# A change to a kernel

A Trainium2 kernel in Tile for eight cores. Each change is traced through the code before it is run; then its result is given, and at the end why.

## The inputs

From the reference program:

~~~python
kernel_name = 'mk_xattn_ffn_d2_seqx_r4_950988'
~~~

The reference program's inputs, by name, type and shape, before any split over the cores:

~~~text
x: bfloat16 [2, 1024, 256]
ctx_768: bfloat16 [2, 64, 192]
L0_xattn_Wq: bfloat16 [256, 256]
L0_xattn_bq: bfloat16 [256]
L0_xattn_Wk: bfloat16 [192, 256]
L0_xattn_bk: bfloat16 [256]
L0_xattn_Wv: bfloat16 [192, 256]
L0_xattn_bv: bfloat16 [256]
L0_xattn_W1: bfloat16 [256, 512]
L0_xattn_b1: bfloat16 [512]
L0_xattn_W2: bfloat16 [512, 256]
L0_xattn_b2: bfloat16 [256]
L0_ffn_wi: bfloat16 [1024, 256]
L0_ffn_bi: bfloat16 [1024]
L0_ffn_wo: bfloat16 [256, 1024]
L0_ffn_bo: bfloat16 [256]
L0_ffn_lora_A: bfloat16 [8, 16, 256]
L0_ffn_lora_B: bfloat16 [8, 1024, 16]
L0_ffn_gate_w: bfloat16 [8, 256]
L0_ffn_gate_b: bfloat16 [8]
L1_xattn_Wq: bfloat16 [256, 256]
L1_xattn_bq: bfloat16 [256]
L1_xattn_Wk: bfloat16 [192, 256]
L1_xattn_bk: bfloat16 [256]
L1_xattn_Wv: bfloat16 [192, 256]
L1_xattn_bv: bfloat16 [256]
L1_ffn_weight: bfloat16 [256, 256]
L1_ffn_disha: bfloat16 [64, 256]
~~~

## The kernel

This version passes the check below.

~~~python
import concourse.tile as tile
from concourse import mybir
import concourse.bass as bass
from concourse.libnrt import PhysicalAddress, get_dma_mask_from_physical, logical_to_physical_core_id
ACTF = mybir.ActivationFunctionType
ALU = mybir.AluOpType
AX = mybir.AxisListType
BF = mybir.dt.bfloat16
F32 = mybir.dt.float32
EPS = 1e-5
ORDER = (
    "xcp.0.1.s mx.0.0 v0 v0c.s S.0.1 qm.1 qc.1.s mx.0.1 sc_.0.0 sc_.0.1 mT.0 mTc.0.v ws wsub.v S.1.0 mx.1.0 S.1.1 pr.0.0 "
    "ex.0.0 pr.0.1 pa sc_.1.1 ex.0.1 mx.1.1 mT.1 pv.0 mTc.1.v rd_.0 o_.0 pac.s pb sc_.1.0 pr.1.0 otr.0 ex.1.0 pbc.v pr.1.1 "
    "ex.1.1 wem oc.0.v h.0.0 h.0.1 wec.v sndA sndB hr.0.0.v hr.0.1.s pv.1 rd_.1 o_.1 kv kvc yb.0 y.0 x1c.0.s otr.1 oc.1.v "
    "yb.1 bn.1.0 xtr.1.0 xcp.1.0.v h.1.0 ag_.1.0 rstd.1.0 h.1.1 g.0 im.0.0 hr.1.0.s sdt.0 hr.1.1.v gl.0 ta.0 im.0.1 tb.0.0 "
    "y.1 sdc.0.s ib.0.0 ib.0.1 x1c.1.s tb.0.1 vsa.0.g vse.0 xtr.1.1 ltr.0 bn.1.1 ag_.1.1 rstd.1.1 am xcp.1.1.v lc.0.s vsb.0 "
    "g.1 gl.1 ta.1 tb.1.0 im.1.1 il.0.0.0 tb.1.1 vsa.1.g as_ r1.0.0.s sdt.1 asb il.0.1.0 r1.0.1.s im.1.0 il.0.0.1 ltr.1 "
    "il.0.1.1 sdc.1.v ib.1.0 zb.0 vse.1 r2.0.0 lc.1.s il.1.0.0 r1.1.0.s r2.0.1 z.0.0 z.0.1 il.1.1.0 ib.1.1 vsb.1 il.1.0.1 "
    "x2_.0 bn.2.0 r1.1.1.s cm r2.1.0 xb.0 cc_.s xtr.2.0 il.1.1.1 vt xcp.2.0.s ag_.2.0 rstd.2.0 r2.1.1 zb.1 sm.0 sa.0 se.0 "
    "z.1.0 z.1.1 wm.0 x2_.1 bn.2.1 vcm ag_.2.1 vtc.s pn.0.g xtr.2.1 vcc.s wu.2 xcp.2.1.v ptr.0 ptc.0.v sm.1 rstd.2.1 sa.1 "
    "se.1 om.0 wu.4 bn.3.0 x3c.0.s xb.1 ag_.3.0 rstd.3.0 pn.1.v ptr.1 ptc.1.v res_.0 wm.1 om.1 bn.3.1 ag_.3.1 rstd.3.1 "
    "x3c.1.v res_.1 wu.1 wu.3 wu.0 wu.5 "
)
def input_shard_spec():
    eight = ("core_a", "core_b", "hbm")
    return {
        "x": ("core_a", ("core_b", "hbm"), None),
        "ctx_768": ("core_a", None, None),
        "L0_ffn_wi": (eight, None),
        "L0_ffn_wo": (None, eight),
        "L0_ffn_lora_A": (eight, None, None),
        "L0_ffn_lora_B": (None, eight, None),
        "L0_ffn_gate_w": (eight, None),
        "L1_ffn_weight": (eight, None),
        "L1_ffn_disha": (None, eight),
        "L1_xattn_Wq": (eight, None),
    }
def kernel(tc, ins, outs):
    nc = tc.nc
    out = outs[0]
    sy, sc, gp, ve = nc.sync, nc.scalar, nc.gpsimd, nc.vector
    with (
        tc.sbuf_pool(name="const", bufs=1) as cp,
        tc.sbuf_pool(name="work", bufs=1) as wp,
        tc.psum_pool(name="ps", bufs=1) as pp,
    ):
        pid = nc.sync.partition_id()
        wallA = wp.tile([128, 8, 290], BF, name="wallA")
        wallB = wp.tile([128, 8, 512], BF, name="wallB")
        every = [wp.tile([128, 8, 256], BF, name="every%d" % t) for t in range(2)]
        pieces = ((0, 0, 64), (0, 64, 128), (1, 0, 48), (1, 48, 96), (1, 96, 128))
        with tc.collective(replica_groups=[list(range(8))], shared_outs=[e[:] for e in every] + [wallA[:], wallB[:]], sems=len(pieces) + 2) as cc:
            with tc.manual_schedule(engines=None):
                res = body(tc, ins, cp, wp, pp, cc, wallA, wallB)
            for arm in tc.SwitchCoreId([mybir.EngineType.Pool], n=128):
                rank = arm.logical % 8
                if rank == 0:
                    cc.wait_entry_barrier(synchronizes=[e[:] for e in every])
                    for sem, (t, lo, hi) in zip(cc.sems[2:], pieces):
                        cc.wait_inc(sem, 3 * 16 + 4 * 8, acquire=[every[t][lo:hi]])
                    continue
                pa = PhysicalAddress.from_phys(logical_to_physical_core_id(arm.logical - rank, arm.node_id_4), node_id=arm.node_id_4)
                mask = get_dma_mask_from_physical(arm.pa.phys, pa.phys)
                for sem, (t, lo, hi) in zip(cc.sems[2:], pieces):
                    cc.remote_dma(every[t][lo:hi, rank, :], res[t][lo:hi, :], remote_sem=sem, pid=pa.pnc, routing_id=pa.rid, dma_engine_mask=mask)
        with tc.If(pid == 0):
            outv = out.rearrange("b (q t p) d -> t p (b q) d", p=128, t=2)
            for t, lo, hi in pieces:
                if lo == 0:
                    sy.dma_start(out=outv[t][:, 0, :], in_=res[t][:])
                sy.dma_start(out=outv[t][lo:hi, 1:8, :], in_=every[t][lo:hi, 1:8, :])
def body(tc, ins, cp, wp, pp, cc, wallA, wallB):
    nc = tc.nc
    sy, sc, gp, ve = nc.sync, nc.scalar, nc.gpsimd, nc.vector
    sc.preload_act_table_set("natural_log_exp_and_others")
    def wide():
        return pp.tile([128, 512], F32, name="wide", tag="wide", bufs=4)
    def rot():
        return pp.tile([128, 512], F32, name="rot", tag="rot", bufs=4)
    def trp():
        return pp.tile([128, 8, 128], BF, name="trp", tag="rot", bufs=4)
    def load(eng, shape, src, name):
        t = cp.tile(shape, BF, name=name)
        eng.dma_start(out=t[:], in_=src if isinstance(src, bass.AP) else src[:, :])
        return t
    def mm(o, l, r, start, stop):
        nc.tensor.matmul(o, lhsT=l, rhs=r, start=start, stop=stop)
    def macc(o, l, r, start=False):
        nc.tensor.matmul(o, lhsT=l, rhs=r, start=start, stop=True, skip_group_check=True)
    def flat(ap):
        return ap.rearrange("p a b -> p (a b)")
    def flat2(t):
        return t[:].rearrange("p j i d -> p (j i d)")
    def copy(eng, o, i):
        if eng is sc:
            sc.copy(out=o, in_=i)
        else:
            eng.tensor_copy(o, i)
    def zero(eng, ap):
        eng.memset(ap.bitcast(F32), 0.0)
    ident = cp.tile([128, 128], BF, name="ident")
    zero(ve, ident[:])
    gp.affine_select(out=ident[:], in_=ident[:], compare_op=ALU.not_equal, fill=1.0, base=0, pattern=[[-1, 128]], channel_multiplier=1)
    def tr(o, i):
        k = i.shape[0]
        nc.tensor.transpose(o, i, ident[0:k, 0:k])
    x_sb = cp.tile([128, 2, 256], BF, name="x_sb")
    sy.dma_start(out=x_sb[:, 0, :], in_=ins["x"][0][0:128, :])
    ctx = load(sc, [64, 192], ins["ctx_768"][0], "ctx")
    wk = load(sy, [96, 2, 256], ins["L0_xattn_Wk"].rearrange("(c p) h -> p c h", p=96), "wk")
    sy.dma_start(out=x_sb[:, 1, :], in_=ins["x"][0][128:256, :])
    row = {}
    def rowtile(eng, names):
        t = cp.tile([128, sum(n for _, n in names)], BF, name="rows_" + names[0][0])
        zero(eng, t[:])
        o = 0
        for k, n in names:
            row[k] = t[:, o:o + n]
            o += n
    def rowload(eng, k, full, n):
        eng.dma_start(out=row[k][0:1, :], in_=ins[full].rearrange("(o d) -> o d", o=1))
    ones = cp.tile([128, 256], BF, name="ones")
    ve.memset(ones[:, 0:128], 1.0)
    rowtile(ve, [("bk", 256), ("bq", 256)])
    rowtile(ve, [("bv", 256)])
    rowload(sc, "bk", "L0_xattn_bk", 256)
    wq = load(sy, [128, 2, 256], ins["L0_xattn_Wq"].rearrange("(c p) h -> p c h", p=128), "wq")
    wis = load(sy, [128, 256], ins["L0_ffn_wi"], "wis")
    las = cp.tile([17, 256], BF, name="las")
    sy.dma_start(out=las[0:16, :], in_=ins["L0_ffn_lora_A"][0])
    sy.dma_start(out=las[16:17, :], in_=ins["L0_ffn_gate_w"][:, :])
    wv = load(sy, [96, 2, 256], ins["L0_xattn_Wv"].rearrange("(c p) h -> p c h", p=96), "wv")
    b1c, b1f = cp.tile([128, 4], BF, name="b1c"), cp.tile([128, 4], F32, name="b1f")
    wgt = load(sy, [32, 256], ins["L1_ffn_weight"], "wgt")
    wos = load(sy, [128, 2, 128], ins["L0_ffn_wo"].rearrange("(c p) f -> p c f", p=128), "wos")
    lbs = load(sy, [128, 8, 16], ins["L0_ffn_lora_B"].rearrange("e p r -> p e r"), "lbs")
    dis = cp.tile([128, 32], BF, name="dis")
    zero(gp, dis[:])
    sy.dma_start(out=dis[0:64, :], in_=ins["L1_ffn_disha"][:, :])
    wq1 = cp.tile([128, 256], BF, name="wq1")
    zero(gp, wq1[:])
    sy.dma_start(out=wq1[0:32, :], in_=ins["L1_xattn_Wq"][:, :])
    w1 = load(sy, [128, 2, 512], ins["L0_xattn_W1"].rearrange("(c p) h -> p c h", p=128), "w1")
    w2 = load(sy, [128, 4, 256], ins["L0_xattn_W2"].rearrange("(c p) h -> p c h", p=128), "w2")
    sy.dma_start(out=b1c[:], in_=ins["L0_xattn_b1"].rearrange("(f p) -> p f", p=128))
    bkv = cp.tile([128, 3, 2], BF, name="bkv")
    sy.dma_start(out=bkv[:, 0, :], in_=ins["L1_xattn_bk"].rearrange("(j p) -> p j", p=128))
    wk1 = load(sy, [96, 2, 256], ins["L1_xattn_Wk"].rearrange("(c p) h -> p c h", p=96), "wk1")
    sy.dma_start(out=bkv[:, 1, :], in_=ins["L1_xattn_bv"].rearrange("(j p) -> p j", p=128))
    wv1 = load(sy, [96, 2, 256], ins["L1_xattn_Wv"].rearrange("(c p) h -> p c h", p=96), "wv1")
    sy.dma_start(out=bkv[:, 2, :], in_=ins["L1_xattn_bq"].rearrange("(j p) -> p j", p=128))
    gbr = cp.tile([128, 8], BF, name="gbr")
    sy.dma_start(out=gbr[:], in_=ins["L0_ffn_gate_b"].rearrange("(o d) -> o d", o=1).to_broadcast([128, 8]))
    cpow = cp.tile([128, 2], F32, name="cpow")
    epst = cp.tile([128, 1], F32, name="epst")
    ve.memset(epst[:], EPS)
    vaug = cp.tile([128, 8, 34], BF, name="vaug")
    zero(ve, flat(vaug[:]))
    ve.memset(vaug[0:64, :, 32:33], 1.0)
    ve.memset(vaug[64:128, :, 33:34], 1.0)
    rowtile(ve, [("bi", 1024)])
    kmask = cp.tile([128, 8], BF, name="kmask")
    ve.tensor_reduce(out=kmask[:], in_=ident[:].rearrange("p (h d) -> p h d", d=16), axis=AX.X, op=ALU.max)
    sel = cp.tile([128, 16, 64], BF, name="sel")
    sc.copy(out=sel[:], in_=ident[:, 0:16].unsqueeze(2).to_broadcast([128, 16, 64]))
    wtile = wide()
    def warm(k, n=128):
        for _ in range(k):
            mm(wtile[:, 0:n], ones[:, 0:128], ident[:, 0:n], True, True)
    ctxT = cp.tile([96, 2, 2, 64], BF, name="ctxT")
    kblk = [cp.tile([128, 8, 64], BF, name="kblk%d" % j) for j in range(2)]
    kT = cp.tile([128, 2, 64], BF, name="kT")
    def ctx_t():
        ps = trp()
        for c in range(2):
            tr(ps[0:96, c, 0:64], ctx[:, c * 96:(c + 1) * 96])
        copy(sc, ctxT[:], ps[0:96, 0:2, 0:64].unsqueeze(2).to_broadcast([96, 2, 2, 64]))
    kps = {}
    def key_bias():
        kps[0] = rot()
        for j in range(2):
            macc(kps[0][:, j * 64:(j + 1) * 64], row["bk"][:, j * 128:(j + 1) * 128], ones[:, 0:64], j == 0)
    def key_mm():
        for j in range(2):
            for c in range(2):
                macc(kps[0][:, j * 64:(j + 1) * 64], wk[:, c, j * 128:(j + 1) * 128], ctxT[:, c, 0, :])
        sc.mul(out=flat(kT[:]), in_=kps[0][:, 0:128], mul=0.25)
    def k_blk(j, eng):
        eng.tensor_tensor(out=kblk[j][:], in0=kT[:, j, :].unsqueeze(1).to_broadcast([128, 8, 64]), in1=kmask[:].unsqueeze(2).to_broadcast([128, 8, 64]), op=ALU.mult)
    def two(shape, name, dt=BF):
        return [wp.tile(shape, dt, name="%s_%d" % (name, t)) for t in range(2)]
    xn0 = two([128, 256], "xn0")
    xT0, xT1, xT2 = (two([128, 2, 128], n) for n in ("xT0", "xT1", "xT2"))
    qT, nm, nmT = two([128, 2, 128], "qT"), two([128, 128], "nm"), two([128, 128], "nmT")
    for t in range(2):
        zero(ve, nmT[t][:])
    sd, sdT = two([128, 128], "sd"), two([128, 128], "sdT")
    P = two([128, 8, 128], "P")
    rd, o_sb, oT = two([128, 8, 2], "rd", F32), two([128, 8, 2, 16], "o"), two([128, 2, 128], "oT")
    hT = [two([128, 2, 128], "hT%d" % t) for t in range(2)]
    x1, x2, x3, res = (two([128, 256], n) for n in ("x1", "x2", "x3", "res"))
    st, ag, rs = ([two(s, n + str(i), F32) for i in range(4)] for s, n in (([128, 6], "st"), ([128, 2], "ag"), ([128, 1], "rs")))
    m8, d8, e8, vs = two([128, 8], "m8", F32), two([128, 8], "d8", F32), two([128, 11], "e8", F32), two([128, 1], "vs", F32)
    gate = two([128, 8], "gate", F32)
    ix, ixf = two([128, 8], "ix", mybir.dt.uint32), two([128, 2], "ixf", F32)
    tm, tmT = two([128, 2, 128], "tm"), two([128, 2, 128], "tmT")
    H1, H = ([two([128, 4, 128], n + str(i)) for i in range(2)] for n in ("H1", "H"))
    s1, n1, p1, pT = two([128, 64], "s1", F32), two([128, 3], "n1", F32), two([128, 64], "p1", F32), two([128, 128], "pT")
    ln, pn1 = two([128, 1], "ln", F32), two([128, 128], "pn1")
    steps = {}
    def step(fn):
        steps[fn.__name__] = fn
        return fn
    ps = {}
    def tr_into(tag, key, srcs, alloc=None):
        ps[key] = (alloc or trp)()
        for c, src in enumerate(srcs):
            tr(ps[key][0:src.shape[1], c, 0:src.shape[0]], src)
    def halves(ap):
        return [ap[:, c * 128:(c + 1) * 128] for c in range(2)]
    def ln_rstd(i, t):
        sc.activation(out=ln[t][:], in_=ag[i][t][:, 1:2], func=ACTF.Ln, bias=epst[:])
        sc.activation(out=rs[i][t][:], in_=ln[t][:], func=ACTF.Exp, scale=-0.5)
    def normed(i, t, src, xn):
        ve.tensor_scalar(out=xn[t][:], in0=src, scalar1=ag[i][t][:, 0:1], scalar2=rs[i][t][:], op0=ALU.subtract, op1=ALU.mult)
    def XS(i, t):
        return x_sb[:, t, :] if i == 0 else ps["o", t][:, 0:256] if i == 3 else (x1, x2)[i - 1][t][:]
    XN, XT = {0: xn0}, {0: xT0, 1: xT1, 2: xT2}
    @step
    def bn(e, i, t):
        ve.bn_stats(out=st[i][t][:], in_=XS(i, t))
    @step
    def ag_(e, i, t):
        ve.bn_aggr(out=ag[i][t][:], in_=st[i][t][:])
    @step
    def rstd(e, i, t):
        if e is gp:
            gp.tensor_tensor(out=ln[t][:], in0=ag[i][t][:, 1:2], in1=epst[:], op=ALU.add)
            gp.tensor_tensor(out=rs[i][t][:], in0=ln[t][:], in1=cpow[:, 1:2], op=ALU.pow)
        else:
            ln_rstd(i, t)
        if i == 1:
            sc.activation(out=sd[t][:, 0:1], in_=ln[t][:], func=ACTF.Exp, scale=0.5)
    @step
    def sdt(e, t):
        tr_into("rot", ("sd", t), [sd[t][:]])
    @step
    def sdc(e, t):
        copy(e, sdT[t][0:1, :], ps["sd", t][0:1, 0, :])
    @step
    def norm(e, i, t):
        normed(i, t, XS(i, t), XN[i])
    @step
    def xtr(e, i, t):
        tr_into("rot", ("xt", i, t), halves((xn0, x1, x2)[i][t][:]))
    @step
    def xcp(e, i, t):
        copy(e, XT[i][t][:], ps["xt", i, t][:, 0:2, :])
    @step
    def qb(e, t):
        p = ps["q", t] = rot()
        for j in range(2):
            macc(p[:, j * 128:(j + 1) * 128], row["bq"][:, j * 128:(j + 1) * 128], ones[:, 0:128], j == 0)
    @step
    def qm(e, t):
        for j in range(2):
            for c in range(2):
                macc(ps["q", t][:, j * 128:(j + 1) * 128], wq[:, c, j * 128:(j + 1) * 128], xT0[t][:, c, :])
    @step
    def qc(e, t):
        copy(e, flat(qT[t][:]), ps["q", t][:, 0:256])
    @step
    def S(e, t, j):
        p = ps["S", t, j] = wide()
        mm(p[:], qT[t][:, j, :], flat(kblk[j][:]), True, True)
    @step
    def mx(e, t, j):
        ve.tensor_reduce(out=nm[t][:, j * 8:(j + 1) * 8], in_=ps["S", t, j][:].rearrange("p (h k) -> p h k", k=64), axis=AX.X, op=ALU.max, negate=True)
    @step
    def mT(e, t):
        tr_into("rot", ("mT", t), [nm[t][:]])
    @step
    def mTc(e, t):
        copy(e, nmT[t][0:16, :], ps["mT", t][0:16, 0, :])
    @step
    def sc_(e, t, j):
        p = ps["sT", t, j] = wide()
        for a in range(4):
            macc(p[:, a * 128:(a + 1) * 128], flat(kblk[j][:, 2 * a:2 * a + 2, :]), qT[t][:, j, :], a == 0)
    @step
    def pr(e, t, j):
        for a in range(4):
            jp = j * 4 + a
            macc(ps["sT", t, j][:, a * 128:(a + 1) * 128], flat(sel[:, 2 * jp:2 * jp + 2, :]), nmT[t][:])
    @step
    def ex(e, t, j):
        sc.activation(out=flat(P[t][:, 4 * j:4 * j + 4, :]), in_=ps["sT", t, j][:], func=ACTF.Exp)
    @step
    def pv(e, t):
        p = ps["pv", t] = rot()
        for jp in range(8):
            mm(p[:, jp * 34:(jp + 1) * 34], P[t][:, jp, :], vaug[:, jp, :], True, True)
    @step
    def rd_(e, t):
        ve.reciprocal(out=rd[t][:], in_=ps["pv", t][:, 0:272].rearrange("p (j c) -> p j c", c=34)[:, :, 32:34])
    @step
    def o_(e, t):
        v = ps["pv", t][:, 0:272].rearrange("p (j c) -> p j c", c=34)
        ve.tensor_tensor(out=o_sb[t][:], in0=v[:, :, 0:32].rearrange("p j (i d) -> p j i d", i=2), in1=rd[t][:].unsqueeze(3).to_broadcast([128, 8, 2, 16]), op=ALU.mult)
    @step
    def otr(e, t):
        tr_into("rot", ("ot", t), halves(flat2(o_sb[t])))
    @step
    def oc(e, t):
        copy(e, oT[t][:], ps["ot", t][:, 0:2, :])
    @step
    def h(e, t, k):
        ps["h", t, k] = wide()
        for f in range(2):
            for c in range(2):
                macc(ps["h", t, k][:, f * 128:(f + 1) * 128], w1[:, c, (2 * k + f) * 128:(2 * k + f + 1) * 128], oT[t][:, c, :], f == 0 and c == 0)
    def relu(e, o, i):
        if e is sc:
            sc.activation(out=o, in_=i, func=ACTF.Relu)
        else:
            ve.tensor_scalar(out=o, in0=i, scalar1=0.0, scalar2=None, op0=ALU.max)
    @step
    def hr(e, t, k):
        for f in (2 * k, 2 * k + 1):
            o, i = hT[t][k][:, f % 2, :], ps["h", t, k][:, (f % 2) * 128:(f % 2 + 1) * 128]
            if e is sc:
                sc.activation(out=o, in_=i, func=ACTF.Relu, bias=b1f[:, f:f + 1])
            else:
                ve.tensor_scalar(out=o, in0=i, scalar1=b1f[:, f:f + 1], scalar2=0.0, op0=ALU.add, op1=ALU.max)
    @step
    def yb(e, t):
        p = ps["y", t] = rot()
        mm(p[:, 0:256], ones[:, 0:128], row["b2"], True, False)
        mm(p[:, 0:256], ident[:], x_sb[:, t, :], False, False)
    @step
    def y(e, t):
        for f in range(4):
            mm(ps["y", t][:, 0:256], hT[t][f // 2][:, f % 2, :], w2[:, f, :], False, f == 3)
    @step
    def x1c(e, t):
        copy(e, x1[t][:], ps["y", t][:, 0:256])
    def g3(t):
        return ps["g", t][:, 0:136].rearrange("p (e r) -> p e r", r=17)
    @step
    def g(e, t):
        ps["g", t] = rot()
        for c in range(2):
            macc(g3(t), xT1[t][:, c, :], wallA[:, :, 256 + c * 17:256 + (c + 1) * 17], c == 0)
    @step
    def gl(e, t):
        ve.scalar_tensor_tensor(out=gate[t][:], in0=g3(t)[:, :, 16], scalar=rs[1][t][:], in1=gbr[:], op0=ALU.mult, op1=ALU.add)
    @step
    def ta(e, t):
        ve.max(out=m8[t][:], in_=gate[t][:])
        ve.max_index(out=ix[t][:], in_max=m8[t][:], in_values=gate[t][:])
        ve.tensor_copy(ixf[t][:], ix[t][:, 0:2])
    @step
    def tb(e, t, k):
        ve.scalar_tensor_tensor(out=tm[t][:, k, :].rearrange("p (e r) -> p e r", r=16), in0=eio[:], scalar=ixf[t][:, k:k + 1], in1=g3(t)[:, :, 0:16], op0=ALU.is_equal, op1=ALU.mult)
    @step
    def vsa(e, t):
        e.tensor_scalar(out=d8[t][:], in0=m8[t][:], scalar1=m8[t][:, 0:1], scalar2=None, op0=ALU.subtract)
    @step
    def vse(e, t):
        sc.activation(out=e8[t][:, 0:8], in_=d8[t][:], func=ACTF.Exp, accum_out=e8[t][:, 8:9])
    @step
    def vsb(e, t):
        ve.reciprocal(out=e8[t][:, 9:10], in_=e8[t][:, 8:9])
        ve.tensor_scalar(out=e8[t][:, 10:11], in0=e8[t][:, 0:1], scalar1=e8[t][:, 1:2], scalar2=e8[t][:, 9:10], op0=ALU.add, op1=ALU.mult)
        ve.tensor_tensor(out=vs[t][:], in0=e8[t][:, 10:11], in1=rs[1][t][:], op=ALU.mult)
    @step
    def ltr(e, t):
        p = ps["lt", t] = rot()
        macc(p[:, 0:128], tm[t][:, 0, :], ident[:], True)
        macc(p[:, 128:256], tm[t][:, 1, :], ident[:])
        macc(p[:, 128:256], tm[t][:, 0, :], nident[:])
    @step
    def lc(e, t):
        copy(e, flat(tmT[t][:]), ps["lt", t][:, 0:256])
    @step
    def im(e, t, b):
        p = ps["i", t, b] = wide()
        for i in range(4):
            for c in range(2):
                macc(p[:, i * 128:(i + 1) * 128], wallA[:, 4 * b + i, c * 128:(c + 1) * 128], xT1[t][:, c, :], i == 0 and c == 0)
    @step
    def ib(e, t, b):
        for i in range(4):
            f = 4 * b + i
            macc(ps["i", t, b][:, i * 128:(i + 1) * 128], row["bi"][:, f * 128:(f + 1) * 128], sdT[t][:])
    @step
    def il(e, t, b, k):
        for i in range(4):
            macc(ps["i", t, b][:, i * 128:(i + 1) * 128], wallB[:, 4 * b + i, 0:128], tmT[t][:, k, :])
    @step
    def r1(e, t, b):
        relu(e, flat(H1[b][t][:]), ps["i", t, b][:])
    @step
    def r2(e, t, b):
        ve.scalar_tensor_tensor(out=flat(H[b][t][:]), in0=ps["i", t, b][:], scalar=0.0, in1=flat(H1[b][t][:]), op0=ALU.max, op1=ALU.add)
    @step
    def zb(e, t):
        p = ps["z", t] = rot()
        mm(p[:, 0:256], sdT[t][:], row["bo"], True, False)
    @step
    def z(e, t, b):
        for i in range(4):
            mm(ps["z", t][:, 0:256], H[b][t][:, i, :], wallB[:, 4 * b + i, 256:512], False, b == 1 and i == 3)
    @step
    def x2_(e, t):
        ve.scalar_tensor_tensor(out=x2[t][:], in0=ps["z", t][:, 0:256], scalar=vs[t][:], in1=x1[t][:], op0=ALU.mult, op1=ALU.add)
    @step
    def sm(e, t):
        p = ps["s", t] = rot()
        for c in range(2):
            mm(p[:, 0:64], xT2[t][:, c, :], a1[:, c, :], c == 0, c == 1)
    @step
    def sa(e, t):
        ve.scalar_tensor_tensor(out=s1[t][:], in0=ps["s", t][:, 0:64], scalar=rs[2][t][:], in1=c1[:], op0=ALU.mult, op1=ALU.add)
        ve.tensor_reduce(out=n1[t][:, 0:1], in_=s1[t][:], axis=AX.X, op=ALU.max, negate=True)
    @step
    def se(e, t):
        sc.activation(out=p1[t][:], in_=s1[t][:], func=ACTF.Exp, bias=n1[t][:, 0:1], accum_out=n1[t][:, 1:2])
    @step
    def pn(e, t):
        if e is gp:
            gp.tensor_tensor(out=n1[t][:, 2:3], in0=n1[t][:, 1:2], in1=cpow[:, 0:1], op=ALU.pow)
            gp.tensor_tensor(out=pn1[t][:, 0:64], in0=p1[t][:], in1=n1[t][:, 2:3].to_broadcast([128, 64]), op=ALU.mult)
        else:
            ve.reciprocal(out=n1[t][:, 2:3], in_=n1[t][:, 1:2])
            ve.tensor_scalar(out=pn1[t][:, 0:64], in0=p1[t][:], scalar1=n1[t][:, 2:3], scalar2=None, op0=ALU.mult)
    @step
    def ptr(e, t):
        tr_into("rot", ("p", t), [pn1[t][:]])
    @step
    def ptc(e, t):
        copy(e, pT[t][0:64, :], ps["p", t][0:64, 0, :])
    @step
    def xb(e, t):
        p = ps["o", t] = wide()
        macc(p[:, 0:256], ident[:], x2[t][:], True)
    @step
    def wm(e, t):
        for c in range(2):
            macc(ps["o", t][:, 256:512], xT2[t][:, c, :], weff(c))
    @step
    def om(e, t):
        macc(ps["o", t][:], pT[t][:], vcat[:])
    @step
    def x3c(e, t):
        copy(e, x3[t][:], ps["o", t][:, 0:256])
    @step
    def res_(e, t):
        ve.scalar_tensor_tensor(out=res[t][:], in0=ps["o", t][:, 256:512], scalar=rs[3][t][:], in1=x3[t][:], op0=ALU.mult, op1=ALU.add)
    @step
    def wu(e, k):
        p = wide()
        mm(p[:], ones[:, 0:128], flat(sel[:, 0:8, :]), True, True)
    @step
    def v0(e):
        p = ps["v0"] = rot()
        macc(p[:, 0:256], ones[:, 0:128], row["bv"], True)
        for c in range(2):
            macc(p[:, 0:256], flat(ctxT[:, c]), wv[:, c, :])
    @step
    def v0c(e):
        v4 = ps["v0"][:, 0:256].rearrange("p (j i d) -> p j i d", i=2, d=16)
        copy(e, vaug[0:64, :, 0:16], v4[0:64, :, 0, :])
        copy(e, vaug[64:128, :, 16:32], v4[64:128, :, 1, :])
    mineA = cp.tile([128, 290], BF, name="mineA")
    mineB = cp.tile([128, 512], BF, name="mineB")
    def weff(c):
        return wallB[:, :, 128 + c * 32:128 + (c + 1) * 32]
    wmean = cp.tile([128, 2], F32, name="wmean")
    wjunk2 = cp.tile([128, 256], BF, name="wjunk2")
    wic, lac = cp.tile([128, 256], BF, name="wic"), cp.tile([128, 256], BF, name="lac")
    @step
    def iw(e):
        sc.activation(out=wjunk2[:], in_=wis[:], func=ACTF.Copy, scale=1.0 / 256, accum_out=wmean[:, 0:1])
    @step
    def lw(e):
        sc.activation(out=wjunk2[0:17, :], in_=las[:], func=ACTF.Copy, scale=1.0 / 256, accum_out=wmean[0:17, 1:2])
    @step
    def iwb(e):
        e.tensor_scalar(out=wic[:], in0=wis[:], scalar1=wmean[:, 0:1], scalar2=None, op0=ALU.subtract)
    @step
    def lwb(e):
        e.tensor_scalar(out=lac[0:17, :], in0=las[:], scalar1=wmean[0:17, 1:2], scalar2=None, op0=ALU.subtract)
    @step
    def pa(e):
        tr_into("rot", "pa", halves(wic[:]) + halves(lac[:]))
    @step
    def pac(e):
        copy(e, mineA[:, 0:256], flat(ps["pa"][:, 0:2, :]))
        copy(e, mineA[:, 256:290].rearrange("p (c r) -> p c r", r=17), ps["pa"][:, 2:4, 0:17])
    def gather(wall, mine, sem, pattern="R p f -> S p R f"):
        inc = cc.remote_dma_broadcast_einops(wall[:], mine[:], remote_sem=sem, repeat=pattern)
        cc.wait_inc(sem, inc, acquire=[wall[:]])
    @step
    def sndA(e):
        gather(wallA, mineA, cc.sems[0])
        gp.tensor_copy(b1f[:], b1c[:])
        gp.iota(eio[:], pattern=[[1, 8], [0, 16]], base=0, channel_multiplier=0, allow_small_or_imprecise_dtypes=True)
        gp.tensor_scalar(out=nident[:], in0=ident[:], scalar1=-1.0, scalar2=None, op0=ALU.mult)
        for t in range(2):
            zero(gp, sdT[t][:])
            zero(gp, sd[t][:])
        zero(gp, flat(k1T[:]))
        zero(gp, flat(v1T[:]))
        zero(gp, vcat[64:128, :])
        gp.memset(cpow[:, 0:1], -1.0)
        gp.memset(cpow[:, 1:2], -0.5)
    @step
    def sndB(e):
        gather(wallB, mineB, cc.sems[1])
        gp.tensor_scalar(out=row["bo"][0:1, :], in0=row["bo"][0:1, :], scalar1=2.0, scalar2=None, op0=ALU.mult)
        zero(gp, aT[64:128, :])
        for t in range(2):
            zero(gp, pT[t][64:128, :])
            zero(gp, pn1[t][:])
    @step
    def pb(e):
        tr_into("rot", "pb", [wos[:, 0, :], wos[:, 1, :], flat(lbs[:])] + halves(wq1[:]))
    @step
    def pbc(e):
        copy(e, mineB[:, 256:512], flat(ps["pb"][:, 0:2, :]))
        copy(e, mineB[:, 0:128], ps["pb"][:, 2, :])
        copy(e, mineB[:, 192:256].rearrange("p (j r) -> p j r", r=32), ps["pb"][:, 3:5, 0:32])
    wsum = cp.tile([32, 1], F32, name="wsum")
    wjunk = cp.tile([32, 256], BF, name="wjunk")
    wcn = cp.tile([128, 256], BF, name="wcn")
    k1T = cp.tile([128, 2, 128], BF, name="k1T")
    v1T = cp.tile([128, 2, 128], BF, name="v1T")
    vcat = cp.tile([128, 512], BF, name="vcat")
    aT = cp.tile([128, 256], BF, name="aT")
    ajunk = cp.tile([64, 256], BF, name="ajunk")
    asum = cp.tile([64, 1], F32, name="asum")
    a1 = cp.tile([128, 2, 64], BF, name="a1")
    c1 = cp.tile([128, 64], F32, name="c1")
    @step
    def ws(e):
        sc.activation(out=wjunk[:], in_=wgt[:], func=ACTF.Copy, scale=1.0 / 256, accum_out=wsum[:])
    @step
    def wsub(e):
        e.tensor_scalar(out=wcn[0:32, :], in0=wgt[:], scalar1=wsum[:], scalar2=None, op0=ALU.subtract)
    @step
    def wem(e):
        p = ps["we"] = rot()
        for c in range(2):
            macc(p[:, c * 32:(c + 1) * 32], wcn[:, c * 128:(c + 1) * 128], ident[:, 0:32], c == 0)
        for c in range(2):
            macc(p[:, c * 32:(c + 1) * 32], flat(rep[:]), dis[:])
    @step
    def wec(e):
        copy(e, mineB[:, 128:192], ps["we"][:, 0:64])
    @step
    def kv(e):
        p = ps["kv"] = rot()
        for j in range(2):
            for c in range(2):
                macc(p[:, j * 64:(j + 1) * 64], wk1[:, c, j * 128:(j + 1) * 128], ctxT[:, c, 0, :], j == 0 and c == 0)
                macc(p[:, 128 + j * 64:128 + (j + 1) * 64], wv1[:, c, j * 128:(j + 1) * 128], ctxT[:, c, 0, :])
    @step
    def kvc(e):
        for i, o in enumerate((k1T, v1T)):
            ve.tensor_tensor(out=o[:, :, 0:64], in0=ps["kv"][:, i * 128:(i + 1) * 128].rearrange("p (j k) -> p j k", j=2), in1=bkv[:, i, :].unsqueeze(2).to_broadcast([128, 2, 64]), op=ALU.add)
    @step
    def vt(e):
        tr_into("rot", "vt", [v1T[:, c, :] for c in range(2)])
    @step
    def vtc(e):
        copy(e, vcat[0:64, 0:256], flat(ps["vt"][0:64, 0:2, :]))
    @step
    def vcm(e):
        p = ps["vc"] = rot()
        for c in range(2):
            mm(p[:, 0:256], v1T[:, c, :], weff(c), c == 0, c == 1)
    @step
    def vcc(e):
        copy(e, vcat[0:64, 256:512], ps["vc"][0:64, 0:256])
    @step
    def am(e):
        p = ps["a"] = rot()
        for j in range(2):
            macc(p[:, 256:320], bkv[:, 2, j:j + 1].to_broadcast([128, 128]), k1T[:, j, 0:64], j == 0)
        for j in range(2):
            macc(p[:, 0:256], k1T[:, j, :], wallB[:, :, 192 + j * 32:192 + (j + 1) * 32])
    @step
    def as_(e):
        sc.activation(out=ajunk[:], in_=ps["a"][0:64, 0:256], func=ACTF.Copy, scale=1.0 / 256, accum_out=asum[:])
    @step
    def asb(e):
        ve.tensor_scalar(out=aT[0:64, :], in0=ps["a"][0:64, 0:256], scalar1=asum[:], scalar2=None, op0=ALU.subtract)
        ve.tensor_copy(c1[:], ps["a"][:, 256:320])
    @step
    def cm(e):
        tr_into("rot", "cm", halves(aT[:]))
    @step
    def cc_(e):
        copy(e, a1[:], ps["cm"][:, 0:2, 0:64])
    def run(order):
        for word in order.split():
            name, *args = word.split(".")
            eng = {"v": ve, "s": sc, "g": gp}.get(args[-1] if args else None)
            if eng:
                args = args[:-1]
            steps[name](eng, *map(int, args))
    eio = cp.tile([128, 8, 16], F32, name="eio")
    rep = cp.tile([128, 2, 64], BF, name="rep")
    nident = cp.tile([128, 128], BF, name="nident")
    rowtile(ve, [("bo", 256)])
    warm(12)
    run("bn.0.0 ag_.0.0 rstd.0.0")
    rowtile(ve, [("b2", 256)])
    for k, full, n in (("bq", "L0_xattn_bq", 256), ("bv", "L0_xattn_bv", 256), ("b2", "L0_xattn_b2", 256)):
        rowload(gp, k, full, n)
    rowload(sy, "bi", "L0_ffn_bi", 1024)
    rowload(sy, "bo", "L0_ffn_bo", 256)
    ctx_t()
    warm(3)
    key_bias()
    warm(1)
    key_mm()
    run("norm.0.0 bn.0.1 xtr.0.0 xcp.0.0.v ag_.0.1 rstd.0.1 qb.0")
    warm(2)
    k_blk(0, ve)
    k_blk(1, gp)
    for t in range(2):
        zero(gp, nm[t][:])
    zero(gp, lac[:])
    zero(gp, wcn[:])
    run("norm.0.1 qm.0 qc.0.s qb.1 S.0.0 xtr.0.1")
    run("iw lw iwb.g lwb.g")
    gp.memset(rep[0:64], -1.0 / 64)
    zero(gp, flat(rep[64:128]))
    gp.affine_select(out=rep[0:64], in_=rep[0:64], compare_op=ALU.not_equal, fill=63.0 / 64, base=0, pattern=[[0, 2], [-1, 64]], channel_multiplier=1)
    run(ORDER)
    return res
~~~

## The check

Each version is built for the chip and then run in the instruction-level simulator with its race detector on. The run must end, and the outputs must be finite and agree with the reference within bounds. A version can fail by a data race, a semaphore race, a deadlock, NaN or inf, wrong values, a read of memory that it has not written, or a refusal by the build. The simulator fills memory that was never written with NaN and refuses most reads of bytes that still belong to an earlier tile. Tile gives a tile its slot at its first write; tiles of one tag take their slots in the order in which the code first writes them, while other ready work may be reordered; a deadlock over slots is found when the kernel is built.

## Change 1, to the kernel above

~~~diff
--- before.py
+++ after.py
@@ -9,17 +9,17 @@
 F32 = mybir.dt.float32
 EPS = 1e-5
 ORDER = (
-    "xcp.0.1.s mx.0.0 v0 v0c.s S.0.1 qm.1 qc.1.s mx.0.1 sc_.0.0 sc_.0.1 mT.0 mTc.0.v ws wsub.v S.1.0 mx.1.0 S.1.1 pr.0.0 "
-    "ex.0.0 pr.0.1 pa sc_.1.1 ex.0.1 mx.1.1 mT.1 pv.0 mTc.1.v rd_.0 o_.0 pac.s pb sc_.1.0 pr.1.0 otr.0 ex.1.0 pbc.v pr.1.1 "
-    "ex.1.1 wem oc.0.v h.0.0 h.0.1 wec.v sndA sndB hr.0.0.v hr.0.1.s pv.1 rd_.1 o_.1 kv kvc yb.0 y.0 x1c.0.s otr.1 oc.1.v "
-    "yb.1 bn.1.0 xtr.1.0 xcp.1.0.v h.1.0 ag_.1.0 rstd.1.0 h.1.1 g.0 im.0.0 hr.1.0.s sdt.0 hr.1.1.v gl.0 ta.0 im.0.1 tb.0.0 "
-    "y.1 sdc.0.s ib.0.0 ib.0.1 x1c.1.s tb.0.1 vsa.0.g vse.0 xtr.1.1 ltr.0 bn.1.1 ag_.1.1 rstd.1.1 am xcp.1.1.v lc.0.s vsb.0 "
-    "g.1 gl.1 ta.1 tb.1.0 im.1.1 il.0.0.0 tb.1.1 vsa.1.g as_ r1.0.0.s sdt.1 asb il.0.1.0 r1.0.1.s im.1.0 il.0.0.1 ltr.1 "
-    "il.0.1.1 sdc.1.v ib.1.0 zb.0 vse.1 r2.0.0 lc.1.s il.1.0.0 r1.1.0.s r2.0.1 z.0.0 z.0.1 il.1.1.0 ib.1.1 vsb.1 il.1.0.1 "
-    "x2_.0 bn.2.0 r1.1.1.s cm r2.1.0 xb.0 cc_.s xtr.2.0 il.1.1.1 vt xcp.2.0.s ag_.2.0 rstd.2.0 r2.1.1 zb.1 sm.0 sa.0 se.0 "
-    "z.1.0 z.1.1 wm.0 x2_.1 bn.2.1 vcm ag_.2.1 vtc.s pn.0.g xtr.2.1 vcc.s wu.2 xcp.2.1.v ptr.0 ptc.0.v sm.1 rstd.2.1 sa.1 "
-    "se.1 om.0 wu.4 bn.3.0 x3c.0.s xb.1 ag_.3.0 rstd.3.0 pn.1.v ptr.1 ptc.1.v res_.0 wm.1 om.1 bn.3.1 ag_.3.1 rstd.3.1 "
-    "x3c.1.v res_.1 wu.1 wu.3 wu.0 wu.5 "
+    "mx.0.0 S.0.1 mx.0.1 xcp.0.1.s qm.1 qc.1.s sc_.0.1 v0 ws mT.0 mTc.0.v S.1.1 sc_.0.0 pr.0.0 v0c.v mx.1.1 pr.0.1 S.1.0 pa "
+    "pb wsub ex.0.0 ex.0.1 pv.0 pac.s mx.1.0 mT.1 mTc.1.s sndA rd_.0 o_.0 pbc.v sc_.1.0 sc_.1.1 pr.1.1 ex.1.1 otr.0 pr.1.0 "
+    "ex.1.0 wem oc.0.v wec.s h.0.0 h.0.1 hr.0.0.v pv.1 rd_.1 o_.1 hr.0.1.s kv yb.0 y.0 x1c.0.s kvc otr.1 oc.1.v bn.1.0 "
+    "ag_.1.0 xtr.1.0 sndB h.1.0 xcp.1.0.s hr.1.0.v h.1.1 yb.1 g.0 rstd.1.0 gl.0 ta.0 im.0.1 tb.0 sdt.0 sdc.0.v hr.1.1.s "
+    "vsa.0.g im.0.0 y.1 x1c.1.s ltr.0 ib.0.0 lc.0.s ib.0.1 bn.1.1 vse.0 xtr.1.1 il.0.1.0 ag_.1.1 rstd.1.1 xcp.1.1.v il.0.0.0 "
+    "g.1 am r1.0.0.s im.1.0 vsb.0 sdt.1 as_ il.0.0.1 r1.0.1.s gl.1 ta.1 tb.1 im.1.1 il.0.1.1 vsa.1.g ltr.1 lc.1.s sdc.1.v "
+    "ib.1.0 r2.0.0 r2.0.1 zb.0 z.0.0 asb il.1.0.0 vse.1 vsb.1 z.0.1 x2_.0 ib.1.1 il.1.1.0 r1.1.0.s r1.1.1.s il.1.0.1 bn.2.0 "
+    "cm xtr.2.0 cc_.s r2.1.0 xcp.2.0.s zb.1 vt ag_.2.0 rstd.2.0 il.1.1.1 r2.1.1 sm.0 sa.0 z.1.0 z.1.1 vcm se.0 vtc.s pn.0.g "
+    "wu.3 wu.5 x2_.1 bn.2.1 vcc.s ag_.2.1 xtr.2.1 xcp.2.1.s xb.0 ptr.0 ptc.0.v sm.1 rstd.2.1 sa.1 se.1 wm.0 om.0 bn.3.0 "
+    "ag_.3.0 pn.1.v rstd.3.0 wu.1 wu.2 ptr.1 x3c.0.s xb.1 wm.1 ptc.1.v om.1 res_.0 bn.3.1 ag_.3.1 x3c.1.v rstd.3.1 wu.0 wu.4 "
+    "res_.1 "
 )
 def input_shard_spec():
     eight = ("core_a", "core_b", "hbm")
@@ -360,8 +360,9 @@
         ve.max_index(out=ix[t][:], in_max=m8[t][:], in_values=gate[t][:])
         ve.tensor_copy(ixf[t][:], ix[t][:, 0:2])
     @step
-    def tb(e, t, k):
-        ve.scalar_tensor_tensor(out=tm[t][:, k, :].rearrange("p (e r) -> p e r", r=16), in0=eio[:], scalar=ixf[t][:, k:k + 1], in1=g3(t)[:, :, 0:16], op0=ALU.is_equal, op1=ALU.mult)
+    def tb(e, t):
+        for k in range(2):
+            ve.scalar_tensor_tensor(out=tm[t][:, k, :].rearrange("p (e r) -> p e r", r=16), in0=eio[:], scalar=ixf[t][:, k:k + 1], in1=g3(t)[:, :, 0:16], op0=ALU.is_equal, op1=ALU.mult)
     @step
     def vsa(e, t):
         e.tensor_scalar(out=d8[t][:], in0=m8[t][:], scalar1=m8[t][:, 0:1], scalar2=None, op0=ALU.subtract)
@@ -547,7 +548,7 @@
         sc.activation(out=wjunk[:], in_=wgt[:], func=ACTF.Copy, scale=1.0 / 256, accum_out=wsum[:])
     @step
     def wsub(e):
-        e.tensor_scalar(out=wcn[0:32, :], in0=wgt[:], scalar1=wsum[:], scalar2=None, op0=ALU.subtract)
+        ve.tensor_scalar(out=wcn[0:32, :], in0=wgt[:], scalar1=wsum[:], scalar2=None, op0=ALU.subtract)
     @step
     def wem(e):
         p = ps["we"] = rot()
@@ -628,10 +629,10 @@
     key_mm()
     run("norm.0.0 bn.0.1 xtr.0.0 xcp.0.0.v ag_.0.1 rstd.0.1 qb.0")
     warm(2)
+    for t in range(2):
+        zero(gp, nm[t][:])
     k_blk(0, ve)
     k_blk(1, gp)
-    for t in range(2):
-        zero(gp, nm[t][:])
     zero(gp, lac[:])
     zero(gp, wcn[:])
     run("norm.0.1 qm.0 qc.0.s qb.1 S.0.0 xtr.0.1")
~~~

### Trace

1. Hunks in order.
 - `ORDER` is rewritten. It changes issue order, first-write order of tags `wide` and `rot` (4 banks each), and the engines of some copies (`v0c.v`, `mTc.1.s`, `wec.s`, `sdc.0.v`, `xcp.1.0.s`, `xcp.2.1.s`, `hr.1.0.v`, `hr.1.1.s`). `sndB` moves away from `sndA`.
 - `tb(e, t, k)` becomes `tb(e, t)` with an inner loop over k on `tm[t]`, `ixf[t]` and the `g` bank.
 - `wsub` uses `ve` instead of `e`.
 - The zeroing of `nm` moves ahead of the two `k_blk` calls, on gpsimd.

2. Does every word still match its function? `run` does `steps[name](eng, *map(int, args))`. The new words are `tb.0` and `tb.1`, one argument each. `wsub` has no suffix, so `eng` is None, and the body now says `ve.tensor_scalar`. `pa`, `pb`, `ws`, `am`, `asb` and `vt` do not use `e`. Each `copy` step in the new list has a suffix, among them `pac.s`, `pbc.v`, `wec.s`, `vtc.s`, `vcc.s`, `cc_.s`, `lc.0.s`, `lc.1.s`. `vsa.0.g`, `vsa.1.g`, `pn.0.g` and `pn.1.v` have theirs as well. No call hits a None engine.

3. Is a `wide` bank requested while its fourth predecessor still has a later user? First writes in order: W0 `wtile`, W1 S.0.0, W2 S.0.1, W3 sc_.0.1, W4 S.1.1, W5 sc_.0.0, W6 S.1.0, W7 sc_.1.0, W8 sc_.1.1, W9 h.0.0, W10 h.0.1, W11 h.1.0, W12 h.1.1, W13 im.0.1, W14 im.0.0, W15 im.1.0, W16 im.1.1, W17 wu.3, W18 wu.5, W19 xb.0, W20 wu.1, W21 wu.2, W22 xb.1, W23 wu.0, W24 wu.4.
 - First trips: W4 needs `wtile`, whose last use is `warm(2)`. W5 needs mx.0.0, W6 needs mx.0.1, and both are earlier.
 - W7's fourth predecessor is sc_.0.1: pr.0.1 and ex.0.1 both precede `sc_.1.0`. W8's is S.1.1, read last by mx.1.1.
 - Middle: the fourth predecessor's last reader is ex.0.0 for W9, mx.1.0 for W10, ex.1.0 for W11, ex.1.1 for W12, hr.0.0 for W13, hr.0.1 for W14, hr.1.0 for W15, hr.1.1.s for W16. `hr.1.1.s` stands before `im.0.0`, so W16 is served.
 - Last: the fourth predecessor's last reader is r2.0.1 for W17, r2.0.0 for W18, r2.1.0 for W19, r2.1.1 for W20. W23's fourth predecessor is `ps["o",0]`, whose last reader `res_.0` stands before `wu.0`.
 Every user precedes the request, so no slot cycle exists here.

4. The same for `rot`. R0 ctx, R1 key, R2 xt00, R3 q0, R4 q1, R5 xt01, R6 v0, R7 mT0, R8 pa, R9 pb, R10 pv0, R11 mT1, R12 ot0, R13 we, R14 pv1, R15 kv, R16 y0, R17 ot1, R18 xt10, R19 y1, R20 g0, R21 sd0, R22 lt0, R23 xt11, R24 g1, R25 a, R26 sd1, R27 lt1, R28 z0, R29 cm, R30 xt20, R31 z1, R32 vt, R33 s0, R34 vc, R35 xt21, R36 p0, R37 s1, R38 p1.
 - Early: the fourth predecessor's last reader is qc.1.s for pa, xcp.0.1.s for pb, `v0c.v` for pv.0, mTc.0.v for mT.1, pac.s for otr.0, pbc.v for wem.
 - Middle: it is kvc for yb.1 (earlier), x1c.0 for g.0, `x1c.1.s` of R19 for xtr.1.1, tb.0 for g.1, sdc.0 for am, lc.0 for sdt.1, tb.1 for zb.0, and for cm `asb`, which stands just after z.0.0 and before `cm`.
 - Late: it is lc.1 for zb.1, x2_.0 for vt, cc_ for sm.0, xcp.2.0 for vcm, x2_.1 for xtr.2.1, vtc for ptr.0, sa.0 for sm.1, vcc for ptr.1.
 All 35 requests (R4 to R38) have their predecessor's readers behind them.

5. Could moving reads expose unwritten bytes? `b1f`, `eio`, `nident`, `sdT`, `sd`, `k1T`, `v1T`, `cpow` are written in `sndA`. First users: hr.0.0.v, kvc, rstd.1.0 (column 0 of `sd`), tb.0, sdc.0.v, ltr.0, pn.0.g; all follow `sndA`. `aT[64:128]`, `pT[64:128]`, `pn1` and the doubled `bo` come from `sndB`; first users asb/cm, ptc/om, pn.0.g, zb.0 follow it. `wcn` is zeroed on gpsimd before `run(ORDER)`, `wsub` follows `ws`, and `wem` follows both.

6. Is `mineB` complete when `sndB` sends it? Columns 256:512, 0:128 and 192:256 come from `pbc.v`, 128:192 from `wec.s`; both precede `sndB`, which covers all 512. `mineA` gets 0:256 and 256:290 from `pac.s`, ahead of `sndA`. wallA is first read at g.0, wallB at il.0.1.0, both after the `cc.wait_inc(... acquire=[wall[:]])` of their gather.

7. Could splitting the sends stall the cores against each other? At `sndA` Pool's queue needs `mineA`, which depends on `pa`, `pac.s`, `iwb`, `lwb`, none of which waits on remote data. `sndB` needs `wec.s` and `pbc.v`; neither reads a wall. All eight cores run the same list, each send on its own semaphore (`cc.sems[0]`, `cc.sems[1]`), so each wait is met by every core's earlier send.

8. Do the two-stage expert sums stay in order? `lc` gives tm0 and tm1−tm0, so r1 must fall between il k=0 and il k=1. For t=0: il.0.0.0, r1.0.0.s, il.0.0.1, r2.0.0; il.0.1.0, r1.0.1.s, il.0.1.1, r2.0.1. For t=1: il.1.0.0, r1.1.0.s, il.1.0.1, r2.1.0; il.1.1.0, r1.1.1.s, il.1.1.1, r2.1.1. Each `ib` precedes its r1, and `im` (start at i=0, c=0) opens each bank. `pr` precedes each `ex`. z runs b=0 then b=1, and `x2_` follows. Values are preserved.

9. The attention side: pv.0 reads `vaug` after `v0c.v`; v0c on Vector reads PSUM partitions 64 to 127 and writes SBUF from 64, legal. `nm` zeroing precedes mx.0.0. y.1 follows both hr.1.0.v and hr.1.1.s. om.0 follows vtc.s, vcc.s, ptc.0.v. sa.0 follows asb (`c1`) and rstd.2.0.

10. Bank collisions: the Trainium skill's PSUM page says ScalarE and VectorE on one bank collide even for two reads. The sharers are `x3c.0.s` against bn.3.0/res_.0, and as_ against asb. Same-bank pairs of two engines within one tile are serialised by Tile, and asb also needs `asum`. Two live tiles never share a bank. `tb` keeps its two writes to disjoint columns on one engine.

11. Weighing: no slot cycle, missing writer, altered sum or illegal operand was found. The riskiest new access is `pv.0` with `v0c` moved late and to Vector; `v0c.v` before `pv.0` closes it, both for `vaug` and for bank R6. The forecast is a pass, with some doubt left for the unprinted collective helper.

Verdict before the run: it passes the check (chance of passing: 91 in 100).

### Result

The version passed the check.

## Why change 1 passed

A near version read memory that it had not written, or went out of bounds:

~~~text
concourse.bass_interp.WorkerFailure: Worker process crashed during simulation: 1 (exit code 1), 2 (exit code 1), 3 (exit code 1), 4 (exit code 1), 5 (exit code 1), 6 (exit code 1), 7 (exit code 1), 8 (exit code 1)
Worker 1 raised RuntimeError: Attempt to read data for sbuf tensor tm_0_268 (id: 120) accessed memory that's uninitialized
(The other workers' errors are in this exception's `raised`, and on stderr.)
~~~

From that version to this one:

~~~diff
--- before.py
+++ after.py
@@ -10,15 +10,15 @@
 EPS = 1e-5
 ORDER = (
-    "xcp.0.1.s S.0.1 v0 mx.0.0 qm.1 ws mx.0.1 sc_.0.1 sc_.0.0 wsub mT.0 qc.1.s S.1.1 mTc.0.v pr.0.1 ex.0.1 S.1.0 pr.0.0 v0c.v "
-    "mx.1.1 mx.1.0 ex.0.0 pb pbc.v pa sc_.1.0 pac.s pv.0 mT.1 mTc.1.s sndA sc_.1.1 rd_.0 wem wec.s pr.1.0 o_.0 otr.0 kv "
-    "pr.1.1 sndB ex.1.0 oc.0.v h.0.1 ex.1.1 h.0.0 hr.0.0.s kvc vt pv.1 hr.0.1.v yb.0 y.0 vtc.v rd_.1 o_.1 otr.1 oc.1.v "
-    "x1c.0.s bn.1.0 yb.1 xtr.1.0 h.1.0 hr.1.0.s xcp.1.0.v h.1.1 im.0.0 g.0 ag_.1.0 hr.1.1.v y.1 rstd.1.0 sdt.0 sdc.0.s im.0.1 "
-    "gl.0 ta.0 tb.0.1 vsa.0.g ib.0.1 x1c.1.s bn.1.1 ag_.1.1 xtr.1.1 xcp.1.1.s ltr.0 lc.0.v am tb.0.0 ib.0.0 rstd.1.1 g.1 gl.1 "
-    "ta.1 vsa.1.g il.0.0.0 im.1.1 vse.0 as_ sdt.1 asb r1.0.0.s tb.1.0 sdc.1.s tb.1.1 il.0.1.0 r1.0.1.s zb.0 il.0.0.1 r2.0.0 "
-    "im.1.0 il.0.1.1 ltr.1 vse.1 ib.1.0 lc.1.s r2.0.1 z.0.0 vsb.0 il.1.0.0 r1.1.0.s z.0.1 il.1.1.0 ib.1.1 vsb.1 r1.1.1.s "
-    "il.1.0.1 x2_.0 xtr.2.0 bn.2.0 cm cc_.s zb.1 r2.1.0 il.1.1.1 ag_.2.0 xcp.2.0.s r2.1.1 rstd.2.0 sm.0 z.1.0 z.1.1 sa.0 se.0 "
-    "x2_.1 bn.2.1 wu.3 ag_.2.1 vcm pn.0.g vcc.s xtr.2.1 xcp.2.1.v wu.0 rstd.2.1 wu.1 ptr.0 xb.0 sm.1 wm.0 ptc.0.v om.0 sa.1 "
-    "se.1 bn.3.0 ag_.3.0 rstd.3.0 pn.1.v xb.1 wm.1 wu.2 ptr.1 ptc.1.v x3c.0.s wu.4 res_.0 om.1 bn.3.1 ag_.3.1 x3c.1.v wu.5 "
-    "rstd.3.1 res_.1 "
+    "mx.0.0 S.0.1 mx.0.1 xcp.0.1.s qm.1 qc.1.s sc_.0.1 v0 ws mT.0 mTc.0.v S.1.1 sc_.0.0 pr.0.0 v0c.v mx.1.1 pr.0.1 S.1.0 pa "
+    "pb wsub ex.0.0 ex.0.1 pv.0 pac.s mx.1.0 mT.1 mTc.1.s sndA rd_.0 o_.0 pbc.v sc_.1.0 sc_.1.1 pr.1.1 ex.1.1 otr.0 pr.1.0 "
+    "ex.1.0 wem oc.0.v wec.s h.0.0 h.0.1 hr.0.0.v pv.1 rd_.1 o_.1 hr.0.1.s kv yb.0 y.0 x1c.0.s kvc otr.1 oc.1.v bn.1.0 "
+    "ag_.1.0 xtr.1.0 sndB h.1.0 xcp.1.0.s hr.1.0.v h.1.1 yb.1 g.0 rstd.1.0 gl.0 ta.0 im.0.1 tb.0 sdt.0 sdc.0.v hr.1.1.s "
+    "vsa.0.g im.0.0 y.1 x1c.1.s ltr.0 ib.0.0 lc.0.s ib.0.1 bn.1.1 vse.0 xtr.1.1 il.0.1.0 ag_.1.1 rstd.1.1 xcp.1.1.v il.0.0.0 "
+    "g.1 am r1.0.0.s im.1.0 vsb.0 sdt.1 as_ il.0.0.1 r1.0.1.s gl.1 ta.1 tb.1 im.1.1 il.0.1.1 vsa.1.g ltr.1 lc.1.s sdc.1.v "
+    "ib.1.0 r2.0.0 r2.0.1 zb.0 z.0.0 asb il.1.0.0 vse.1 vsb.1 z.0.1 x2_.0 ib.1.1 il.1.1.0 r1.1.0.s r1.1.1.s il.1.0.1 bn.2.0 "
+    "cm xtr.2.0 cc_.s r2.1.0 xcp.2.0.s zb.1 vt ag_.2.0 rstd.2.0 il.1.1.1 r2.1.1 sm.0 sa.0 z.1.0 z.1.1 vcm se.0 vtc.s pn.0.g "
+    "wu.3 wu.5 x2_.1 bn.2.1 vcc.s ag_.2.1 xtr.2.1 xcp.2.1.s xb.0 ptr.0 ptc.0.v sm.1 rstd.2.1 sa.1 se.1 wm.0 om.0 bn.3.0 "
+    "ag_.3.0 pn.1.v rstd.3.0 wu.1 wu.2 ptr.1 x3c.0.s xb.1 wm.1 ptc.1.v om.1 res_.0 bn.3.1 ag_.3.1 x3c.1.v rstd.3.1 wu.0 wu.4 "
+    "res_.1 "
 )
 def input_shard_spec():
@@ -361,6 +361,7 @@
         ve.tensor_copy(ixf[t][:], ix[t][:, 0:2])
     @step
-    def tb(e, t, k):
-        ve.scalar_tensor_tensor(out=tm[t][:, k, :].rearrange("p (e r) -> p e r", r=16), in0=eio[:], scalar=ixf[t][:, k:k + 1], in1=g3(t)[:, :, 0:16], op0=ALU.is_equal, op1=ALU.mult)
+    def tb(e, t):
+        for k in range(2):
+            ve.scalar_tensor_tensor(out=tm[t][:, k, :].rearrange("p (e r) -> p e r", r=16), in0=eio[:], scalar=ixf[t][:, k:k + 1], in1=g3(t)[:, :, 0:16], op0=ALU.is_equal, op1=ALU.mult)
     @step
     def vsa(e, t):
~~~

The weak place is `tm[t]`. `ltr` consumes both halves: `macc(p[:, 0:128], tm[t][:, 0, :], ident[:], True)`, then `tm[t][:, 1, :]`, then `tm[t][:, 0, :]` again. Only `tb` writes them.

In the near version the halves were separate words, and `ORDER` ran `tb.0.1`, then `ltr.0 lc.0.v am`, and only then `tb.0.0`. The message says `tm_0_268` was read while uninitialized. It names no instruction, but `ltr` is the only reader of `tm`, and half 0 is the only half not yet written at `ltr.0`, so the read is a matmul of `ltr.0` on half 0. For t=1 both `tb.1.0` and `tb.1.1` stood before `ltr.1`, which fits a message about `tm_0`.

Tile takes dependencies from the order traced, so a writer placed after its reader is only made to wait for that reader.

Here `for k in range(2):` inside `tb(e, t)` fills both halves in one word, and `tb.0` precedes `ltr.0`, `tb.1` precedes `ltr.1`. No word order can now split them. The kernel before the change was protected by order alone: `tb.0.0` and `tb.0.1` both preceded `ltr.0`.

The other moved reads also follow their writers: `v0c.v` before `pv.0`, `wec.s` before `sndB`.

On a chip. No chip run of this version is shown, and a pass in the simulator leaves that open.

The trace in hindsight. The forecast was right. Steps 3 to 9 carried it: the first-write lists (25 `wide` tiles, 39 `rot` tiles, 35 of the latter requests beyond the first four) recount correctly, and the writers listed precede their readers.

Step 10 is false in its list of sharers: in each of the four `i` banks, `r1` on Scalar and `r2` on Vector also read one bank. The verdict stands, because the Tile ordering that step 10 names covers those pairs too, and `il` with k=1 writes the bank between them. The pass was also reached with a gap. Step 8 uses tm0 and tm1−tm0 but no step places `tb.0` before `ltr.0` or `tb.1` before `ltr.1`. Step 11 denies a missing writer without that check and calls `pv.0` the riskiest access.

The result settles, in simulation, the doubt step 11 left over the unprinted collective helper.

To carry over. When a reordered word list drives the kernel and one word writes only part of a tile, check that every part's word precedes the first word that reads the whole tile; here that is both halves of `tm[t]` before `ltr`.
